# A change to a kernel

A Trainium2 kernel in raw Bass. Each change is traced through the code before it is run; then its result is given, and at the end why.

## The inputs

The reference program's inputs, by name, type and shape:

~~~text
x: float32 [2, 1024, 256]
ctx_1024: float32 [2, 77, 256]
g_xattn: float32 [1]
g_ffn: float32 [1]
L0_xattn_Wq: float32 [256, 256]
L0_xattn_bq: float32 [256]
L0_xattn_Wk: float32 [256, 256]
L0_xattn_bk: float32 [256]
L0_xattn_Wv: float32 [256, 256]
L0_xattn_bv: float32 [256]
L0_ffn_gamma: float32 [256]
L0_ffn_beta: float32 [256]
L0_ffn_router_w: float32 [8, 256]
L0_ffn_W1: float32 [8, 256, 1024]
L0_ffn_W2: float32 [8, 1024, 256]
~~~

## The kernel

This version passes the check below. Parts that the changes do not touch are left out, as marked.

~~~python
from contextlib import ExitStack
import concourse.bass as bass
from concourse import mybir
ALU = mybir.AluOpType
ACT = mybir.ActivationFunctionType
AX = mybir.AxisListType
F32, F16, BF16, I32 = mybir.dt.float32, mybir.dt.float16, mybir.dt.bfloat16, mybir.dt.int32
P = 128
B, S, D = 2, 1024, 256
C = 77
KD = D // P
NT = B * S // P
G = 4
NG = NT // G
E, H = 8, 1024
HC = H // P
CX = C + E
TOP = 2
PAIRS = TOP * NT
GAP = 3
BY_PE = 2
ACT_LANES = 4
OWN = GAP * E
OVER = max(min((TOP * B * S - m * (GAP * P + 1 - P)) // P, m * (B * S // P - GAP)) for m in range(1, E + 1))
TILES = OWN + OVER
EPS = 1e-5
TEMP = 1.5
BETA = 1.0 / D ** 0.5
FILL = [[], [1], [], [], []]
FILL_UPPER = [[1], [2], [], [3], []]
ROUTING_UPPER = []
LATE_LOWER = [[2], [3], [4], [5], [6], [7], [8], [9], [], [10], [11], [], [12], [13], [], [14], [15]]
LATE_UPPER = [[n for n in ns if n not in ROUTING_UPPER + sum(FILL_UPPER, [])] for ns in LATE_LOWER]
W_SCALE, X_SCALE, H_SCALE = 64.0, 16.0, 16.0
CHUNK = KD * H
NW = 2 * E
AHEAD = 3
PEELED = len(LATE_LOWER)
WARM = [12, 2, 8, 12, 4]
UNUSED = TOP * B * S
SURE = 37
BODY = 6
ORDER = list(range(OWN - 6)) + [OWN]
for n in range(6):
    ORDER += [OWN - 6 + n, OWN + 1 + 2 * n, OWN + 2 + 2 * n]
assert len(ORDER) == SURE and sorted(ORDER) == list(range(SURE))
ORDER += range(SURE, TILES)
FIRST_OVER = ORDER.index(OWN)
def own_expert(j):
    return ORDER[j] // GAP if ORDER[j] < OWN else None
def over_no(j):
    return ORDER[j] - OWN
def just_added(j):
    i = j - 1
    while i > 0 and own_expert(i) is not None and own_expert(i) == own_expert(i - 1):
        i -= 1
    return range(i, j)
def gated_attention_moe(nc, x, ctx, g_x, g_f, wq, bq, wk, bk, wv, bv, gamma, beta, router, w1, w2, out):
    with ExitStack() as stack:
        def sb(name, shape, dt=F32):
            return stack.enter_context(nc.sbuf_tensor(name, shape, dt))
        def sem(name):
            return stack.enter_context(nc.semaphore(name))
        u_rows = nc.dram_tensor("u_rows", [B * S, D], F32, kind="Internal").ap()
        z_rows = nc.dram_tensor("z_rows", [B * S + GAP * P, D], F32, kind="Internal").ap()
        w_rows = nc.dram_tensor("w_rows", [UNUSED + GAP * P, 1], F32, kind="Internal").ap()
        ps = stack.enter_context(nc.psum_tensor("ps", [P, 8, 512], F32))
        w = sb("w", [P, AHEAD * CHUNK + NW * 2 * CHUNK], F16)
        w_hi, w_lo = w[:, 0:NW * 2 * CHUNK], w[:, AHEAD * CHUNK:]
        def raw(n):
            return w_lo[:, n * 2 * CHUNK:(n + 1) * 2 * CHUNK].bitcast(F32)
        def half(which, n):
            return which[:, n * 2 * CHUNK:n * 2 * CHUNK + CHUNK]
        never_loaded = w[:, CHUNK:2 * CHUNK].bitcast(F32)
        setup = sb("setup", [P, 3072])
        xs = sb("xs", [P, NT, D])
        arena = sb("arena", [P, 7168])
        def view(start, cols, dt=F32):
            return arena[:, start:start + cols].bitcast(dt) if dt != F32 else arena[:, start:start + cols]
# ... lines 80 to 101 left out
        dstf = view(5780, TILES)
# ... lines 103 to 106 left out
        unused_row = view(6850, -(-TILES // GAP) * GAP)
        zeros = view(7112, GAP)
        pair, src, dst = view(6960, TILES, I32), view(7010, TILES, I32), view(7060, TILES, I32)
        ug = setup[:, 0:4 * D].rearrange("p (s d) -> p s d", s=4)
        gb_row = setup[:, 1024:1024 + 2 * D]
# ... lines 112 to 115 left out
        xh, xl = x_halves[:, :, 0:KD], x_halves[:, :, KD:2 * KD]
        hh = view(1792, 3 * H // 2, F16).rearrange("p (s h) -> p s h", s=3)
        hl = view(3328, 3 * H // 2, F16).rearrange("p (s h) -> p s h", s=3)
        ys = view(4864, 3 * D).rearrange("p (s d) -> p s d", s=3)
        w1_here = xs[:].rearrange("p t d -> p (t d)").bitcast(F16).rearrange("p (b c n) -> p b c n", b=2, c=2)
        ident = sb("ident", [P, P])
        before = sb("before", [P, P], BF16)
        ones_b = sb("ones_b", [P, P], BF16)
        ones_f = sb("ones_f", [P, P])
        lane_no = never_loaded[:, 896:896 + P]
        choice_lane = sb("choice_lane", [P, TOP])
        expert_no = sb("expert_no", [P, G, E])
        ttile_no = sb("ttile_no", [P, NT])
        first_no = sb("first_no", [P, E])
        expo = sb("expo", [P, G])
        vectors = sb("vectors", [P, D + 2 + B * CX])
        bv_sb, g_sb = vectors[:, 0:D], vectors[:, D:D + 2]
        s_bias = vectors[:, D + 2:].rearrange("p (b c) -> p b c", b=B)
        tg = sb("tg", [P, 2])
        cols = sb("cols", [P, KD, 12])
        v_sb = sb("v_sb", [P, B * D])
        gk = sb("gk", [P, KD, B, CX])
        rg = sb("rg", [P, KD, E])
        rgc = gk[:, :, 0, C:CX]
        r_bias = sb("r_bias", [P, E])
# ... lines 141 to 145 left out
        def score_bank(g):
            return ps[:, 2 + 4 * (g % 2), 0:G * CX].rearrange("p (i c) -> p i c", i=G)
# ... lines 148 to 160 left out
        lg = sb("lg", [P, 2, G, E])
        top = sb("top", [P, NT, E])
        top_no = sb("top_no", [P, NT, E], mybir.dt.uint32)
        sel = sb("sel", [P, TOP, NT, E])
        none = sb("none", [P, E], BF16)
        sel_sum = sb("sel_sum", [P, NT * E], BF16)
        edge = sb("edge", [P, E + 1])
        ecnt = sb("ecnt", [P, 4, E])
        ecnt_i = sb("ecnt_i", [P, 2, E], I32)
        slot_w = sb("slot_w", [P, 3])
        etab = sb("etab", [1, TILES + 1], I32)
        smx = never_loaded[:, 864:864 + 2 * NT].rearrange("p (n t) -> p n t", n=2)
        wts = never_loaded[:, 832:832 + TOP * NT].rearrange("p (k t) -> p k t", k=TOP)
        x_in = [sem(f"x_in{g}") for g in range(NG)]
        rows_in, wq_in, wk_in, wv_in, vectors_in = (sem(n) for n in ("rows_in", "wq_in", "wk_in", "wv_in", "vectors_in"))
        x_biased = sem("x_biased")
        w_in = [sem(f"w_in{n}") for n in range(NW)]
        const_made, const_chain, edge_made, pad_written = (
            sem(n) for n in ("const_made", "const_chain", "edge_made", "pad_written"))
        w_hi_made, w_lo_made = sem("w_hi_made"), sem("w_lo_made")
        setup_pe, setup_copied, vectors_made = sem("setup_pe"), sem("setup_copied"), sem("vectors_made")
        ident_made, gates_made, gb16_made = sem("ident_made"), sem("gates_made"), sem("gb16_made")
        stats1, pow1, xn_made = sem("stats1"), sem("pow1"), sem("xn_made")
        x_turned, xT_made = sem("x_turned"), sem("xT_made")
        scored, centred, exped = sem("scored"), sem("centred"), sem("exped")
# ... lines 186 to 195 left out
        lanes_off, act_lanes = sem("lanes_off"), sem("act_lanes")
        at_tile_made, lanes_made, etab_made, codes_made = (
            sem(n) for n in ("at_tile_made", "lanes_made", "etab_made", "codes_made"))
        dve_step = sem("dve_step")
        gathered = [sem(f"gathered{s}") for s in range(4)]
        scattered = [sem(f"scattered{s}") for s in range(3)]
        uT_ready, xf_made, xh_made, x_ready = sem("uT_ready"), sem("xf_made"), sem("xh_made"), sem("x_ready")
        xg_made, xr_made, upper_rows, rows_split, gb_spread, gb_made = (
            sem(n) for n in ("xg_made", "xr_made", "upper_rows", "rows_split", "gb_spread", "gb_made"))
        rows_turned = [sem(f"rows_turned{s}") for s in range(3)]
        h_ready, silu_done = sem("h_ready"), sem("silu_done")
        hh_made, split_done = sem("hh_made"), sem("split_done")
        y_ready, y_out = sem("y_ready"), sem("y_out")
        z_written, weights_made, w_written, dst_made, out_written = (
            sem(n) for n in ("z_written", "weights_made", "w_written", "dst_made", "out_written"))
        weighed = [sem(f"weighed{s}") for s in range(3)]
        w1_in = [sem(f"w1_in{b}") for b in range(2)]
        N_ROWS, N_VECTORS = 6, 3
        N_CONST = 10
        x_view = x.rearrange("b (p i) d -> b p i d", p=P)
        u_view = u_rows.rearrange("(p t) d -> p t d", p=P)
        def group(ap, g):
            return ap[g // 2, :, G * (g % 2):G * (g % 2) + G, :]
        def weight_source(n):
            e = n // 2
            if n % 2 == 0:
                return w1[e].rearrange("(k p) n -> p k n", p=P)
            return w2[e].rearrange("(c p) n -> p c n", p=P)
        def run_tiles(eng, engine, step, drain, more=None):
            for j in range(SURE):
                step(j, j % BODY, j // 3)
            drain(SURE)
            eng.wait_ge(etab_made, 1)
            with eng.If(tiles_used(engine) > SURE):
                if more:
                    more()
                for j in range(SURE, TILES):
                    step(j, j % BODY, j // 3)
                drain(TILES)
        def tiles_used(engine):
            return nc.values_load(etab[0:1, TILES:TILES + 1], engines=(engine,), min_val=0, max_val=TILES,
                                  skip_runtime_bounds_check_because="a count of tiles, which the shapes bound")
        def turned_before(j):
            return sum(1 for i in range(BY_PE, j + 1) if i % 3 == j % 3)
        def late(which, j):
            return which[j] if isinstance(j, int) and j < PEELED else []
        block = stack.enter_context(nc.Block())
        @block.sync
        def _(sp):
            def load_x(g):
                sp.dma_start(xs[:, G * g:G * g + G, :], group(x_view, g)).then_inc(x_in[g], 16)
            load_x(0)
            for w_sb, w, landed in ((wk_sb, wk, wk_in), (wq_sb, wq, wq_in), (wv_sb, wv, wv_in)):
                sp.dma_start(w_sb, w.rearrange("(k p) n -> p k n", p=P)).then_inc(landed, 16)
            load_x(1)
            for g in range(2, NG):
                load_x(g)
            def load_weights(n):
                shape = "p (k n) -> p k n"
                sp.dma_start(raw(n).rearrange(shape, k=KD if n % 2 == 0 else HC), weight_source(n)).then_inc(w_in[n], 16)
            for n in range(NW):
                load_weights(n)
            def turn(j):
                sp.wait_ge(rows_split, j - BY_PE + 1)
                if j >= 3:
                    sp.wait_ge(h_ready, 2 * (j - 2))
                sp.dma_start_transpose(out=x_halves[:, j % 3], in_=halves[:, j % 2]).then_inc(rows_turned[j % 3], 16)
            for j in range(BY_PE, SURE + 2):
                turn(j)
            sp.wait_ge(etab_made, 1)
            with sp.If(tiles_used(mybir.EngineType.SP) > SURE):
                for j in range(SURE + 2, TILES):
                    turn(j)
            def added(n):
                sp.wait_ge(scattered[(n - 1) % 3], 16 * ((n - 1) // 3 + 1))
            sp.wait_ge(etab_made, 1)
            with sp.If(tiles_used(mybir.EngineType.SP) > SURE):
                added(TILES)
            with sp.Else():
                added(SURE)
            sp.dma_start(out.rearrange("b (p i) d -> p b (i d)", p=P),
                         z_rows[0:B * S].rearrange("(p b i) d -> p b (i d)", p=P, b=B)).then_inc(out_written, 16)
            sp.wait_ge(out_written, 16)
        @block.gpsimd
        def _(pool):
            pool.memset(ident[:], 0.0).then_inc(const_chain, 1)
            pool.wait_ge(const_chain, 1)
            pool.affine_select(out=ident[:], in_=ident[:], compare_op=ALU.not_equal, fill=1.0, base=0,
                               pattern=[[-1, P]], channel_multiplier=1).then_inc(ident_made, 1)
            pool.memset(vectors[:], 0.0).then_inc(vectors_made, 1)
            pool.memset(ones_b[:], 1.0).then_inc(warm_made, 1)
            pool.wait_ge(vectors_made, 1)
            pool.dma_start(bv_sb[0:1], bv.unsqueeze(0)).then_inc(vectors_in, 16)
            pool.dma_start(g_sb[0:1, 0:1], g_x.unsqueeze(0)).then_inc(vectors_in, 16)
            pool.dma_start(g_sb[0:1, 1:2], g_f.unsqueeze(0)).then_inc(vectors_in, 16)
            pool.memset(expo[:], -0.5).then_inc(const_made, 1)
            pool.memset(ones_f[:], 1.0).then_inc(const_made, 1)
            pool.wait_ge(const_made, 1)
            def power_x(g):
                pool.wait_ge(stats1, g + 1)
                pool.tensor_tensor(rstd1[:, g % 2], var1[:, g % 2], expo[:], ALU.pow).then_inc(pow1, 1)
                if g >= 2:
                    pool.wait_ge(pow1, g + 1)
                    pool.tensor_tensor(x_bias[:, g % 2], x_bias[:, g % 2], rstd1[:, g % 2], ALU.mult).then_inc(x_biased, 1)
            def power_x2(g):
# ... lines 301 to 310 left out
                pool.wait_ge(res_gated, g + 1)
                pool.tensor_tensor(res_scale[:, 1, g], res_scale[:, 0, g], ones_f[:, 0:G], ALU.add).then_inc(res_coded, 1)
                pool.tensor_tensor(res_scale[:, 2, g], res_scale[:, 0, g], less_mean[:, g], ALU.mult).then_inc(res_coded, 1)
            power_x(0)
            power_x(1)
            pool.memset(edge[:, 0:1], float(P * GAP * (E - 1))).then_inc(edge_made, 1)
            pool.memset(none[:], 0.0).then_inc(none_made, 1)
            pool.memset(zeros, 0.0).then_inc(edge_made, 1)
            pool.wait_ge(edge_made, 2)
            pool.dma_start(w_rows[UNUSED:UNUSED + GAP * P].rearrange("(p i) o -> p (i o)", p=P),
                           zeros).then_inc(pad_written, 16)
            pool.memset(before[:], 1.0).then_inc(const_chain, 1)
            pool.wait_ge(const_chain, 2)
            pool.affine_select(out=before[:], in_=before[:], compare_op=ALU.is_gt, fill=0.0, base=0,
                               pattern=[[1, P]], channel_multiplier=-1).then_inc(const_made, 1)
            def numbers(ap, pattern, base, channel):
                pool.iota(ap, pattern=pattern, base=base, channel_multiplier=channel,
                          allow_small_or_imprecise_dtypes=True).then_inc(const_made, 1)
            numbers(lane_no, [[1, P]], 0, 0)
            numbers(tile_no, [[1, TILES]], 0, 0)
            numbers(first_no[:], [[GAP, E]], -GAP * (E - 1), 0)
            numbers(choice_lane[:], [[NT * P, TOP]], NT, NT)
            numbers(ttile_no[:], [[1, NT]], 0, 0)
            numbers(expert_no[:], [[0, G], [1, E]], 0, 0)
            numbers(unused_row, [[0, -(-TILES // GAP)], [P, GAP]], UNUSED + NT, 1)
            for t in range(NG):
                if t == 0:
                    power_x(2)
                    power_x(3)
                power_x2(t)
            for k in range(TOP):
                pool.wait_ge(at_tile_made, k + 1)
                pool.tensor_tensor(coded[:, k, :, 1], at_tile[:, k],
                                   ttile_no[:].unsqueeze(2).to_broadcast([P, NT, TILES]), ALU.mult).then_inc(codes_made, 1)
            def gather(j):
                col = ORDER[min(j, TILES - 1)]
                pool.indirect_dma_start(out=ug[:, j % 4], out_offset=None, in_=u_rows,
                                        in_offset=bass.IndirectOffsetOnAxis(ap=src[:, col:col + 1], axis=0)
                                        ).then_inc(gathered[j % 4], 16)
            for g in range(NG):
                pool.wait_ge(u_written[g], 16)
            pool.wait_ge(index_made, 1)
            for j in range(4):
                gather(j)
            def weigh(j):
                pool.indirect_dma_start(out=slot_w[:, j % 3:j % 3 + 1], out_offset=None, in_=w_rows,
                                        in_offset=bass.IndirectOffsetOnAxis(ap=pair[:, ORDER[j]:ORDER[j] + 1], axis=0)
                                        ).then_inc(weighed[j % 3], 16)
            pool.wait_ge(uT_ready, 1)
            gather(4)
            pool.wait_ge(pad_written, 16)
            pool.wait_ge(w_written, 16)
            for j in range(3):
                weigh(j)
            pool.wait_ge(z_written, 48)
            pool.wait_ge(dst_made, 1)
            def add_rows(j):
                pool.wait_ge(y_out, j + 1)
                for i in just_added(j) if j > 0 and (own_expert(j) is None or own_expert(j) != own_expert(j - 1)) else ():
                    pool.wait_ge(scattered[i % 3], 16 * (i // 3 + 1))
                pool.indirect_dma_start(out=z_rows, out_offset=bass.IndirectOffsetOnAxis(ap=dst[:, ORDER[j]:ORDER[j] + 1], axis=0),
                                        in_=ys[:, j % 3], in_offset=None, bounds_check=B * S - 1, oob_is_err=False, compute_op=ALU.add).then_inc(scattered[j % 3], 16)
            def rows_of(j):
                if j - 4 < BY_PE:
                    pool.wait_ge(uT_ready, j - 3)
                else:
                    pool.wait_ge(rows_split, j - 3 - BY_PE)
                gather(j)
            for j in (5, 6):
                rows_of(j)
            for j in range(SURE):
                if j + 7 <= SURE + 1:
                    rows_of(j + 7)
                add_rows(j)
                if j + 3 < SURE:
                    weigh(j + 3)
            pool.wait_ge(etab_made, 1)
            with pool.If(tiles_used(mybir.EngineType.Pool) > SURE):
                for j in range(SURE + 2, SURE + 6):
                    rows_of(j)
                for j in range(SURE, SURE + 3):
                    weigh(j)
                for j in range(SURE, TILES):
# ... lines 394 to 396 left out
                    if j + 3 < TILES:
                        weigh(j + 3)
                pool.wait_ge(scattered[(TILES - 1) % 3], 16 * ((TILES - 1) // 3 + 1))
            with pool.Else():
                pool.wait_ge(scattered[(SURE - 1) % 3], 16 * ((SURE - 1) // 3 + 1))
                for j in range(SURE, SURE + 2):
                    pool.wait_ge(gathered[j % 4], 16 * (j // 4 + 1))
        @block.scalar
        def _(act):
            def upper(n):
                act.wait_ge(w_in[n], 16)
                if n >= 2:
                    act.wait_ge(w_lo_made, n - 1)
                act.activation(half(w_hi, n), raw(n), ACT.Copy, scale=W_SCALE).then_inc(w_hi_made, 1)
            def copy(to, of):
                act.activation(to, of, ACT.Copy).then_inc(setup_copied, 1)
            def turned_x(g):
                act.wait_ge(x_turned, g + 1)
                for k in range(KD):
                    act.activation(xT[:, k], ps[:, k], ACT.Copy).then_inc(xT_made, 1)
            def load_rows(to, of):
                act.dma_start(to, of).then_inc(rows_in, 16)
# ... lines 419 to 428 left out
            for k in range(KD):
                act.activation(rg[:, k], cols[:, k, 4:12], ACT.Copy, scale=cols[:, k, 2:3]).then_inc(setup_copied, 1)
            act.wait_ge(setup_pe, 2)
            copy(wqT, ps[:, 4].rearrange("p (m d) -> p m d", m=KD))
# ... lines 433 to 442 left out
            copy(r_bias[:], ps[:, 7, 200:208])
            act.activation(gb16[:], cols[:, :, 2:4], ACT.Copy, scale=X_SCALE).then_inc(gb16_made, 1)
            def norm_x(g):
                act.wait_ge(x_biased, g - 1)
                act.wait_ge(x_turned, g - 1)
                for i in range(G):
                    ins = act.activation(xn[g % 2][:, i], xs[:, G * g + i], ACT.Identity, bias=x_bias[:, g % 2, i:i + 1],
                                         scale=rstd1[:, g % 2, i:i + 1])
                ins.then_inc(xn_made, 1)
            def norm_u(g):
                act.wait_ge(pow2, g + 1)
                if g >= 2:
                    act.wait_ge(u_written[g - 2], 16)
                for i in range(G):
                    ins = act.activation(ub[:, g % 2, i], xs[:, G * g + i], ACT.Identity, bias=u_bias[:, g, i:i + 1],
                                         scale=rstd2[:, 0, g, i:i + 1])
                ins.then_inc(u_made, 1)
            def store_u(g):
                act.wait_ge(u_made, g + 1)
                act.dma_start(u_view[:, G * g:G * g + G, :], ub[:, g % 2]).then_inc(u_written[g], 16)
            def exponentials(g):
                act.wait_ge(centred, g + 1)
                for i in range(G):
                    ins = act.activation(pr[:, g % 2, i], score_bank(g)[:, i, 0:C], ACT.Exp, scale=BETA,
                                         bias=small[:, 0, i:i + 1], accum_out=den[:, g % 2, i:i + 1])
                ins.then_inc(exped, 1)
# ... lines 469 to 474 left out
            for t in range(NG):
                act.wait_ge(p_turned, t + 1)
                act.activation(pT[0:C], ps[0:C, 3], ACT.Copy).then_inc(pT_made, 1)
                if t == 0:
                    act.wait_ge(setup_pe, 6)
# ... lines 480 to 496 left out
                for n in FILL_UPPER[t][:1] if t == 3 else ():
                    upper(n)
                if t >= 1:
                    norm_u(t - 1)
                    store_u(t - 1)
                for n in FILL_UPPER[t] if t < 3 else ():
                    upper(n)
            def residual(g):
                act.wait_ge(res_coded, 2 * g + 2)
                for t in range(G * g, G * g + G):
                    act.activation(xs[:, t], xs[:, t], ACT.Identity, bias=res_scale[:, 2, g, t % G:t % G + 1],
                                   scale=res_scale[:, 1, g, t % G:t % G + 1]).then_inc(res_made, 1)
            def write_z(part):
                act.wait_ge(res_made, part.stop)
                act.dma_start(z_rows[0:B * S].rearrange("(p t) d -> p t d", p=P)[:, part], xs[:, part]).then_inc(z_written, 16)
            act.wait_ge(gb_spread, 1)
            act.activation(gb_row, ps[:, 3], ACT.Copy, scale=X_SCALE).then_inc(gb_made, 1)
            half_nt = slice(0, NT // 2), slice(NT // 2, NT)
            residual(0)
            residual(1)
            norm_u(NG - 1)
            store_u(NG - 1)
            write_z(half_nt[0])
            residual(2)
            residual(3)
            write_z(half_nt[1])
            act.dma_start(z_rows[B * S:B * S + GAP * P].rearrange("(p t) d -> p t d", p=P), xs[:, 0:GAP]).then_inc(z_written, 16)
            for k in range(TOP):
                act.wait_ge(at_tile_made, k + 1)
                act.activation(coded[:, k, :, 0], at_tile[:, k], ACT.Copy, scale=choice_lane[:, k:k + 1]).then_inc(lanes_made, 1)
            act.wait_ge(u_written[NG - 1], 16)
            for n in range(PAIRS - ACT_LANES, PAIRS):
                act.activation(lane_off[:, n - PAIRS + ACT_LANES], lane_no, ACT.Abs, scale=-1.0,
                               bias=slot[:, 2, n:n + 1]).then_inc(lanes_off, 1)
            act.wait_ge(lanes_off, ACT_LANES)
            act.activation(at_lane[:, PAIRS - ACT_LANES:PAIRS], lane_off, ACT.Relu, scale=-1.0,
                           bias=ones_f[:, 0:1]).then_inc(act_lanes, 1)
            for n in ROUTING_UPPER:
                upper(n)
            act.wait_ge(w_centred, 1)
            act.activation(top[:], top[:], ACT.Exp, scale=1.0 / TEMP).then_inc(w_exped, 1)
            def place(j):
                return nc.values_load(etab[0:1, bass.ds(j, 1)] if not isinstance(j, int) else etab[0:1, j:j + 1],
                                      engines=(mybir.EngineType.Activation,), min_val=0, max_val=(E - 1) * 4 * CHUNK,
                                      skip_runtime_bounds_check_because="the table's entries are clamped to the experts")
            def fetch(n):
                if n == 0:
                    act.wait_ge(w_lo_made, NW - 1)
                at = place(OWN + n)
                act.dma_start(w1_here[:, n % 2, 0], w_hi[:, bass.ds(at, CHUNK)]).then_inc(w1_in[n % 2], 16)
                act.dma_start(w1_here[:, n % 2, 1], w_lo[:, bass.ds(at, CHUNK)]).then_inc(w1_in[n % 2], 16)
            def step(j, phase, turn):
                s = phase % 3
# ... lines 550 to 555 left out
                for half in range(2):
                    act.wait_ge(silu_done, j * 2 + (half + 1))
                    if not isinstance(j, int) or j > 2:
                        act.wait_ge(y_ready, j - 2)
                    act.activation(hh[:, s, 512 * half:512 * half + 512], ps[:, 2 + half], ACT.Copy,
                                   scale=H_SCALE).then_inc(hh_made, 1)
                if j == FIRST_OVER - 2:
                    fetch(0)
                    fetch(1)
                if own_expert(j) is None and over_no(j) + 2 < (SURE if j < SURE else TILES) - OWN:
                    fetch(over_no(j) + 2)
                for n in late(LATE_UPPER, j + 1):
                    upper(n)
            act.activation(small[:, 0, 0:1], edge[:, 0:1], ACT.Silu)
            act.wait_ge(weights_made, 1)
            act.dma_start(w_rows[0:UNUSED].rearrange("(k p t) o -> p k (t o)", k=TOP, p=P), wts[:]).then_inc(w_written, 16)
            act.wait_ge(etab_made, 1)
            act.wait_ge(z_written, 48)
            def drain(n):
                pass
            def more():
                for n in (SURE - OWN, SURE - OWN + 1):
                    fetch(n)
            run_tiles(act, mybir.EngineType.Activation, step, drain, more)
        @block.vector
        def _(dve):
            steps = [0]
            def link(ins):
                steps[0] += 1
                ins.then_inc(dve_step, 1)
                dve.wait_ge(dve_step, steps[0])
            def lower(n):
                dve.wait_ge(w_hi_made, n + 1)
                dve.scalar_tensor_tensor(out=half(w_lo, n), in0=raw(n), scalar=W_SCALE, in1=half(w_hi, n),
                                         op0=ALU.mult, op1=ALU.subtract).then_inc(w_lo_made, 1)
            def moments(g, which):
                for i in range(G):
                    ins = dve.bn_stats(stats[:, i], xs[:, G * g + i])
                link(ins)
                for i in range(G):
                    ins = dve.bn_aggr(mv[:, which, g % 2, i], stats[:, i])
                link(ins)
            def variance_x(g):
                dve.wait_ge(x_in[g], 16)
                moments(g, 0)
                dve.tensor_scalar(x_bias[:, g % 2], mv[:, 0, g % 2, :, 0], -1.0, None, ALU.mult)
                dve.tensor_scalar(var1[:, g % 2], mv[:, 0, g % 2, :, 1], EPS, None, ALU.add).then_inc(stats1, 1)
            def norm_x(g):
                if g == 1:
                    dve.wait_ge(setup_pe, 3)
                dve.wait_ge(pow1, g + 1)
                for i in range(G):
                    ins = dve.tensor_scalar(xn[g % 2][:, i], xs[:, G * g + i], mv[:, 0, g % 2, i, 0:1],
                                            rstd1[:, g % 2, i:i + 1], ALU.subtract, ALU.mult)
                ins.then_inc(xn_made, 1)
            def spread_x(g):
                dve.wait_ge(pow1, g + 1)
                link(dve.tensor_tensor(sd1[:, g % 2], var1[:, g % 2], rstd1[:, g % 2], ALU.mult))
            def centre(g):
                dve.wait_ge(scored, g + 1)
                scores = score_bank(g)
                if g >= 2:
                    spread_x(g)
                link(dve.tensor_reduce(small[:, 1], scores[:, :, 0:C], AX.X, ALU.max))
                link(dve.tensor_tensor(lg_x[:, g % 3], scores[:, :, C:CX], sd1[:, g % 2].unsqueeze(2).to_broadcast([P, G, E]),
                                       ALU.mult))
                dve.tensor_scalar(small[:, 0], small[:, 1], -BETA, None, ALU.mult).then_inc(centred, 1)
            def attend(g):
                dve.wait_ge(exped, g + 1)
# ... lines 625 to 638 left out
                dve.tensor_scalar(less_mean[:, g], mean, -1.0, None, ALU.mult)
                dve.tensor_scalar(var2[:, 1, g], var, EPS, None, ALU.add).then_inc(stats2, 1)
                dve.wait_ge(logits_done, g + 1)
                dve.tensor_tensor(lg[:, g % 2], ps[:, 7, 400:400 + G * E].rearrange("p (i e) -> p i e", i=G),
                                  gate[:, g % 2].unsqueeze(2).to_broadcast([P, G, E]), ALU.mult).then_inc(u_logits_read, 1)
            def logits(g):
                dve.wait_ge(u_logits_read, g + 1)
                link(dve.tensor_tensor(lg[:, g % 2], lg[:, g % 2], lg_x[:, g % 3], ALU.add))
                dve.wait_ge(pow2, g + 1)
                link(dve.tensor_tensor(lg[:, g % 2], lg[:, g % 2], rstd2[:, 0, g].unsqueeze(2).to_broadcast([P, G, E]), ALU.mult))
                link(dve.tensor_tensor(lg[:, g % 2], lg[:, g % 2], r_bias[:].unsqueeze(1).to_broadcast([P, G, E]), ALU.add))
            def choose(g):
# ... lines 651 to 661 left out
                dve.tensor_tensor(sel_sum[:, G * E * g:G * E * (g + 1)].rearrange("p (i e) -> p i e", i=G),
                                  sel[:, 0, own], sel[:, 1, own], ALU.add).then_inc(ranked, 1)
            variance_x(0)
            norm_x(0)
# ... lines 666 to 709 left out
            link(dve.tensor_reduce(slot[:, 0], picked.rearrange("p k t e -> p (k t) e"), AX.X, ALU.add))
            link(dve.tensor_tensor(slot_i[:, 0], slot[:, 0], ahead_of_own.rearrange("p k t -> p (k t)"), ALU.add))
            dve.tensor_scalar(slot_i[:, 1], slot_i[:, 0], 7, None, ALU.arith_shift_right)
            link(dve.tensor_scalar(slot_i[:, 2], slot_i[:, 0], P - 1, None, ALU.bitwise_and))
            link(dve.tensor_copy(slot[:, 1:3], slot_i[:, 1:3]))
            tile_of = slot[:, 1].rearrange("p (k t) -> p k t", k=TOP)
            for k in range(TOP):
                ins = dve.tensor_tensor(at_tile[:, k], tile_no.unsqueeze(1).to_broadcast([P, NT, TILES]),
                                        tile_of[:, k].unsqueeze(2).to_broadcast([P, NT, TILES]), ALU.is_equal)
                ins.then_inc(at_tile_made, 1)
            for n in range(0, PAIRS - ACT_LANES, 8):
                m = min(8, PAIRS - ACT_LANES - n)
                if n == 24:
                    dve.wait_ge(u_written[NG - 1], 16)
                dve.tensor_tensor(at_lane[:, n:n + m], lane_no.unsqueeze(1).to_broadcast([P, m, P]),
                                  slot[:, 2, n:n + m].unsqueeze(2).to_broadcast([P, m, P]), ALU.is_equal).then_inc(coded_made, 1)
            dve.wait_ge(coded_out, 1)
            code = ps[:, 7, 256:256 + TILES]
            link(dve.scalar_tensor_tensor(out=dstf, in0=code, scalar=0.0, in1=unused_row[:, 0:TILES],
                                          op0=ALU.is_equal, op1=ALU.mult))
            link(dve.scalar_tensor_tensor(out=pair, in0=code, scalar=float(-NT), in1=dstf, op0=ALU.add, op1=ALU.add))
            dve.tensor_scalar(src, pair, B * S - 1, None, ALU.bitwise_and).then_inc(index_made, 1)
            link(dve.tensor_scalar(slot_i2, pair, 12, 11, ALU.arith_shift_right, ALU.arith_shift_left))
            dve.wait_ge(index_made, 1)
            dve.tensor_tensor(dst, src, slot_i2, ALU.add).then_inc(dst_made, 1)
            link(dve.scalar_tensor_tensor(out=ecnt[0:1, 3], in0=edge[0:1, 1:E + 1], scalar=1.0 / P, in1=first_no[0:1],
                                          op0=ALU.mult, op1=ALU.add))
            link(dve.scalar_tensor_tensor(out=ecmp, in0=tile_no[0:1, 0:OVER].unsqueeze(2).to_broadcast([1, OVER, E]),
                                          scalar=float(-GAP), in1=ecnt[0:1, 3].unsqueeze(1).to_broadcast([1, OVER, E]),
                                          op0=ALU.add, op1=ALU.is_ge))
            link(dve.tensor_reduce(etab_f, ecmp, AX.X, ALU.add))
            dve.tensor_scalar(etab[:, TILES:TILES + 1], ecnt[0:1, 3, E - 1:E], float(OWN + GAP), None, ALU.add)
            dve.tensor_scalar(etab[:, OWN:TILES], etab_f, float(E - 1), float(4 * CHUNK), ALU.min, ALU.mult).then_inc(etab_made, 1)
            link(dve.tensor_copy(smx[:, 0], top[:, :, 0]))
            dve.tensor_tensor(top[:], top[:], smx[:, 0].unsqueeze(2).to_broadcast([P, NT, E]), ALU.subtract).then_inc(w_centred, 1)
            dve.wait_ge(w_exped, 1)
            link(dve.tensor_reduce(smx[:, 1], top[:], AX.X, ALU.add))
            link(dve.reciprocal(smx[:, 0], smx[:, 1]))
            link(dve.tensor_scalar(smx[:, 1], smx[:, 0], tg[:, 1:2], 1.0 / (W_SCALE * H_SCALE), ALU.mult, ALU.mult))
            for k in range(TOP):
                ins = dve.tensor_tensor(wts[:, k], top[:, :, k], smx[:, 1], ALU.mult)
            ins.then_inc(weights_made, 1)
            def prepare(j, s):
                dve.wait_ge(uT_ready, j + 1)
                for k in range(KD):
                    ins = dve.tensor_scalar(xf[:, k], ps[:, 6, k * P:(k + 1) * P], gb16[:, k, 0:1], gb16[:, k, 1:2],
                                            ALU.mult, ALU.add)
                ins.then_inc(xf_made, 1)
                dve.wait_ge(xf_made, j + 1)
                dve.tensor_copy(xh[:, s], xf).then_inc(xh_made, 1)
                dve.wait_ge(xh_made, j + 1)
                dve.tensor_tensor(xl[:, s], xf, xh[:, s], ALU.subtract).then_inc(x_ready, 1)
            def split_rows(j):
                dve.wait_ge(gathered[j % 4], 16 * (j // 4 + 1))
                dve.tensor_tensor(xg, ug[:, j % 4], gb_row[:, 0:D], ALU.mult).then_inc(xg_made, 1)
                dve.wait_ge(xg_made, j - BY_PE + 1)
                dve.tensor_tensor(xr, xg, gb_row[:, D:2 * D], ALU.add).then_inc(xr_made, 1)
                dve.wait_ge(xr_made, j - BY_PE + 1)
                if j - 2 >= BY_PE:
                    dve.wait_ge(rows_turned[(j - 2) % 3], 16 * turned_before(j - 2))
                dve.tensor_copy(halves[:, j % 2, 0:D], xr).then_inc(upper_rows, 1)
                dve.wait_ge(upper_rows, j - BY_PE + 1)
                dve.tensor_tensor(halves[:, j % 2, D:2 * D], xr, halves[:, j % 2, 0:D], ALU.subtract).then_inc(rows_split, 1)
            def evacuate(j, s, turn):
                dve.wait_ge(y_ready, j + 1)
                if not isinstance(turn, int) or turn > 0:
                    dve.wait_ge(scattered[s], turn * 16)
                dve.wait_ge(weighed[s], turn * 16 + 16)
                dve.tensor_scalar(ys[:, s], ps[:, 7, 0:D], slot_w[:, s:s + 1], None, ALU.mult).then_inc(y_out, 1)
            def lower_hidden(j, s):
                for half in range(2):
                    part = slice(512 * half, 512 * half + 512)
                    dve.wait_ge(hh_made, j * 2 + (half + 1))
                    dve.scalar_tensor_tensor(out=hl[:, s, part], in0=ps[:, 2 + half], scalar=H_SCALE, in1=hh[:, s, part],
                                             op0=ALU.mult, op1=ALU.subtract).then_inc(split_done, 1)
# ... lines 785 to 799 left out
            def drain(n):
                evacuate(n - 2, (n - 2) % 3, (n - 2) // 3)
                evacuate(n - 1, (n - 1) % 3, (n - 1) // 3)
            run_tiles(dve, mybir.EngineType.DVE, step, drain)
        @block.tensor
        def _(pe):
            def keep_warm(times, bank):
                for _ in range(times):
                    pe.matmul(ps[:, bank].rearrange("p (n q) -> p n q", n=4), ones_b[:],
                              ones_b[:].unsqueeze(1).to_broadcast([P, 4, P]), start=True, stop=True)
# ... lines 810 to 837 left out
            def turn_x(g):
                pe.wait_ge(xn_made, g + 1)
                for i in range(G):
                    for k in range(KD):
                        ins = pe.transpose(ps[:, k, i * P:(i + 1) * P], xn[g % 2][:, i, k * P:(k + 1) * P], ident[:])
                ins.then_inc(x_turned, 1)
            def score(g):
                if g >= 2:
                    pe.wait_ge(exped, g - 1)
                b = g // 2
                pe.matmul(score_bank(g), ones_f[:], s_bias[:, b].unsqueeze(1).to_broadcast([P, G, CX]), start=True, stop=False)
                pe.wait_ge(xT_made, KD * (g + 1))
                for i in range(G):
                    for k in range(KD):
                        ins = pe.matmul(score_bank(g)[:, i], xT[:, k, i * P:(i + 1) * P],
                                        gk[:, k, b], start=False, stop=(i == G - 1 and k == KD - 1))
                ins.then_inc(scored, 1)
            def turn_p(g):
                pe.wait_ge(exped, g + 1)
                for i in range(G):
                    ins = pe.transpose(ps[0:C, 3, i * P:(i + 1) * P], pr[:, g % 2, i], ident[:])
                ins.then_inc(p_turned, 1)
            def attend(g):
                pe.wait_ge(pT_made, g + 1)
                if g >= 1:
                    pe.wait_ge(x2_made, g)
                for i in range(G):
                    ins = pe.matmul(ps[:, 4 + i // 2, D * (i % 2):D * (i % 2) + D], pT[0:C, i * P:(i + 1) * P],
                                    v_sb[0:C, (g // 2) * D:(g // 2 + 1) * D], start=True, stop=True)
                ins.then_inc(attended, 1)
            def turn_v(b, bank):
                for k in range(KD):
                    ins = pe.transpose(ps[:, bank, k * C:(k + 1) * C], v_sb[0:C, b * D + k * P:b * D + (k + 1) * P], ident[0:C, 0:C])
                ins.then_inc(setup_pe, 1)
            def route_v(b, bank):
                for k in range(KD):
                    ins = pe.matmul(ps[0:C, bank, 320:320 + E], vT[:, k, b], rgc[:, k], start=(k == 0), stop=(k == KD - 1))
                ins.then_inc(setup_pe, 1)
            def route(g):
                if g >= 1:
                    pe.wait_ge(u_logits_read, g)
                for i in range(G):
                    ins = pe.matmul(ps[:, 7, 400 + i * E:400 + (i + 1) * E], pT[0:C, i * P:(i + 1) * P], vr[0:C, g // 2],
                                    start=True, stop=True)
                ins.then_inc(logits_done, 1)
# ... lines 883 to 900 left out
            def values(b, bank):
                for k in range(KD):
                    pe.matmul(ps[0:C, bank, 0:D], ctxT[:, k, b * C:(b + 1) * C], wv_sb[:, k], start=(k == 0), stop=False)
                return pe.matmul(ps[0:C, bank, 0:D], ones_f[:, 0:C], bv_sb, start=False, stop=True)
# ... lines 905 to 941 left out
            def count(t):
                later = NT - t
                ins = pe.matmul(ps[:, 1, (t + 1) * E:(NT + 1) * E].rearrange("p (t e) -> p t e", e=E), ones_b[:],
                                sel_sum[:, t * E:(t + 1) * E].unsqueeze(1).to_broadcast([P, later, E]),
                                start=False, stop=(t == NT - 1))
                return ins
            def rank(t, n):
                pe.matmul(ps[:, 1, t * E:(t + n) * E], before[:], sel_sum[:, t * E:(t + n) * E], start=False, stop=False)
# ... lines 950 to 962 left out
            for n in range(PAIRS):
# ... lines 964 to 967 left out
                if n % NT == 0:
                    pe.wait_ge(codes_made, n // NT + 1)
                    pe.wait_ge(lanes_made, n // NT + 1)
                for c in range(2):
# ... lines 972 to 974 left out
            def turn_rows(j):
                pe.wait_ge(gathered[j % 4], 16 * (j // 4 + 1))
                if j > 0:
                    pe.wait_ge(x_ready, j)
                for k in range(KD):
                    ins = pe.transpose(ps[:, 6, k * P:(k + 1) * P], ug[:, j % 4, k * P:(k + 1) * P], ident[:])
                ins.then_inc(uT_ready, 1)
            def hidden(j, s, between=None):
                if j < BY_PE:
                    pe.wait_ge(x_ready, j + 1)
                else:
                    pe.wait_ge(rows_turned[s], 16 * turned_before(j))
                e = own_expert(j)
                if e is not None:
# ... lines 989 to 1006 left out
            def back(j, s, at):
                pe.wait_ge(split_done, j * 2 + 2)
                pe.wait_ge(w_lo_made, 2 * own_expert(j) + 2 if own_expert(j) is not None else NW)
                if not isinstance(j, int) or j > 0:
                    pe.wait_ge(y_out, j)
                o = ps[:, 7, 0:D]
                for c in range(HC):
                    first = at + (2 * CHUNK + c * D)
                    part = slice(first, first + D) if own_expert(j) is not None else bass.ds(first, D)
                    hi, lo = hh[:, s, c * P:(c + 1) * P], hl[:, s, c * P:(c + 1) * P]
                    pe.matmul(o, hi, w_hi[:, part], start=(c == 0), stop=False)
                    pe.matmul(o, hi, w_lo[:, part], start=False, stop=False)
                    ins = pe.matmul(o, lo, w_hi[:, part], start=False, stop=(c == HC - 1))
                ins.then_inc(y_ready, 1)
            def place(j):
                if own_expert(j) is not None:
                    return 4 * CHUNK * own_expert(j)
                return nc.values_load(etab[0:1, ORDER[j]:ORDER[j] + 1],
                                      engines=(mybir.EngineType.PE,), min_val=0, max_val=(E - 1) * 4 * CHUNK,
                                      skip_runtime_bounds_check_because="the table's entries are clamped to the experts")
            known = {}
            def step(j, phase, turn):
                s = phase % 3
                if j == FIRST_OVER:
                    pe.wait_ge(etab_made, 1)
                at = place(j)
                if j + 1 < BY_PE:
                    hidden(j, s, lambda: turn_rows(j + 1))
                else:
                    hidden(j, s)
                if j not in (0, SURE):
                    back(j - 1, (s + 2) % 3, known["last"])
                known["last"] = at
            keep_warm(WARM[3], 0)
            turn_rows(0)
            keep_warm(WARM[4], 0)
            def drain(n):
                back(n - 1, (n - 1) % 3, place(n - 1))
            run_tiles(pe, mybir.EngineType.PE, step, drain)
_INS = ["x", "ctx_1024", "g_xattn", "g_ffn", "L0_xattn_Wq", "L0_xattn_bq", "L0_xattn_Wk", "L0_xattn_bk",
        "L0_xattn_Wv", "L0_xattn_bv", "L0_ffn_gamma", "L0_ffn_beta", "L0_ffn_router_w", "L0_ffn_W1", "L0_ffn_W2"]
def kernel(**inputs):
    import numpy as _np
    import concourse.bacc as _bacc
    from concourse import mybir as _mybir
    from concourse.bass_utils import run_bass_kernel_spmd as _run
    nc = _bacc.Bacc("TRN2", target_bir_lowering=False, num_devices=1)
    arrays, args = {}, []
    for name in _INS:
        a = _np.ascontiguousarray(inputs[name])
        arrays[f"in_{name}"] = a
        args.append(nc.dram_tensor(f"in_{name}", a.shape, _mybir.dt.from_np(a.dtype), kind="ExternalInput").ap())
    out = nc.dram_tensor("out_0", (B, S, D), F32, kind="ExternalOutput").ap()
# ... lines 1060 to 1063 left out
~~~

## The check

Each version is built for the chip and then run in the instruction-level simulator with its race detector on. The run must end, and the outputs must be finite and agree with the reference within bounds. A version can fail by a data race, a semaphore race, a deadlock, NaN or inf, wrong values, a read of memory that it has not written, or a refusal by the build. The simulator fills memory that was never written with NaN and refuses most reads of bytes that still belong to an earlier tile. The race detector takes semaphore waits and drains, with what follows from them, as order. Queue order serves between TensorE's matmuls and transposes, except in the row-tile case below; on another engine it does not order a compute instruction's write after an earlier compute instruction's read, whatever the distance. It also counts as data races, when nothing orders them, two engines on one PSUM bank and 32-partition quadrant, reads included; two matmuls from different row tiles of one tiling mode into one bank and quadrant; and two Pool instructions in which different Q7 cores both read or both write the same 16 partitions, the cores being counted from each operand's start partition. A wait on an engine's compute instruction covers its earlier compute instructions. Most reads of SBUF or PSUM bytes last written under another tensor's name are refused, padding included.

## Change 1, to the kernel above

~~~diff
--- before.py
+++ after.py
@@ -62,7 +62,6 @@
         def sem(name):
             return stack.enter_context(nc.semaphore(name))
         u_rows = nc.dram_tensor("u_rows", [B * S, D], F32, kind="Internal").ap()
-        z_rows = nc.dram_tensor("z_rows", [B * S + GAP * P, D], F32, kind="Internal").ap()
         w_rows = nc.dram_tensor("w_rows", [UNUSED + GAP * P, 1], F32, kind="Internal").ap()
         ps = stack.enter_context(nc.psum_tensor("ps", [P, 8, 512], F32))
         w = sb("w", [P, AHEAD * CHUNK + NW * 2 * CHUNK], F16)
@@ -125,7 +124,7 @@
         lane_no = never_loaded[:, 896:896 + P]
         choice_lane = sb("choice_lane", [P, TOP])
         expert_no = sb("expert_no", [P, G, E])
-        ttile_no = sb("ttile_no", [P, NT])
+        ttile_no = never_loaded[:, 864:864 + TOP * NT].rearrange("p (k t) -> p k t", k=TOP)
         first_no = sb("first_no", [P, E])
         expo = sb("expo", [P, G])
         vectors = sb("vectors", [P, D + 2 + B * CX])
@@ -170,6 +169,7 @@
         slot_w = sb("slot_w", [P, 3])
         etab = sb("etab", [1, TILES + 1], I32)
         smx = never_loaded[:, 864:864 + 2 * NT].rearrange("p (n t) -> p n t", n=2)
+        wts_turned = never_loaded[0:TOP * NT, 0:P]
         wts = never_loaded[:, 832:832 + TOP * NT].rearrange("p (k t) -> p k t", k=TOP)
         x_in = [sem(f"x_in{g}") for g in range(NG)]
         rows_in, wq_in, wk_in, wv_in, vectors_in = (sem(n) for n in ("rows_in", "wq_in", "wk_in", "wv_in", "vectors_in"))
@@ -206,14 +206,14 @@
         h_ready, silu_done = sem("h_ready"), sem("silu_done")
         hh_made, split_done = sem("hh_made"), sem("split_done")
         y_ready, y_out = sem("y_ready"), sem("y_out")
-        z_written, weights_made, w_written, dst_made, out_written = (
-            sem(n) for n in ("z_written", "weights_made", "w_written", "dst_made", "out_written"))
+        z_written, weights_made, w_written, dst_made, weights_turned, weights_copied = (
+            sem(n) for n in ("z_written", "weights_made", "w_written", "dst_made", "weights_turned", "weights_copied"))
         weighed = [sem(f"weighed{s}") for s in range(3)]
         w1_in = [sem(f"w1_in{b}") for b in range(2)]
         N_ROWS, N_VECTORS = 6, 3
         N_CONST = 10
-        x_view = x.rearrange("b (p i) d -> b p i d", p=P)
-        u_view = u_rows.rearrange("(p t) d -> p t d", p=P)
+        x_view, out_view = (ap.rearrange("b (i p) d -> b p i d", p=P) for ap in (x, out))
+        u_view = u_rows.rearrange("(t p) d -> p t d", p=P)
         def group(ap, g):
             return ap[g // 2, :, G * (g % 2):G * (g % 2) + G, :]
         def weight_source(n):
@@ -268,14 +268,14 @@
                     turn(j)
             def added(n):
                 sp.wait_ge(scattered[(n - 1) % 3], 16 * ((n - 1) // 3 + 1))
+            sp.wait_ge(z_written, 32)
             sp.wait_ge(etab_made, 1)
             with sp.If(tiles_used(mybir.EngineType.SP) > SURE):
-                added(TILES)
+                for n in range(TILES - 2, TILES + 1):
+                    added(n)
             with sp.Else():
-                added(SURE)
-            sp.dma_start(out.rearrange("b (p i) d -> p b (i d)", p=P),
-                         z_rows[0:B * S].rearrange("(p b i) d -> p b (i d)", p=P, b=B)).then_inc(out_written, 16)
-            sp.wait_ge(out_written, 16)
+                for n in range(SURE - 2, SURE + 1):
+                    added(n)
         @block.gpsimd
         def _(pool):
             pool.memset(ident[:], 0.0).then_inc(const_chain, 1)
@@ -329,10 +329,10 @@
             numbers(lane_no, [[1, P]], 0, 0)
             numbers(tile_no, [[1, TILES]], 0, 0)
             numbers(first_no[:], [[GAP, E]], -GAP * (E - 1), 0)
-            numbers(choice_lane[:], [[NT * P, TOP]], NT, NT)
-            numbers(ttile_no[:], [[1, NT]], 0, 0)
+            numbers(choice_lane[:], [[0, TOP]], 1, 1)
+            numbers(ttile_no, [[B * S, TOP], [P, NT]], 0, 0)
             numbers(expert_no[:], [[0, G], [1, E]], 0, 0)
-            numbers(unused_row, [[0, -(-TILES // GAP)], [P, GAP]], UNUSED + NT, 1)
+            numbers(unused_row, [[0, -(-TILES // GAP)], [P, GAP]], UNUSED + 1, 1)
             for t in range(NG):
                 if t == 0:
                     power_x(2)
@@ -341,7 +341,7 @@
             for k in range(TOP):
                 pool.wait_ge(at_tile_made, k + 1)
                 pool.tensor_tensor(coded[:, k, :, 1], at_tile[:, k],
-                                   ttile_no[:].unsqueeze(2).to_broadcast([P, NT, TILES]), ALU.mult).then_inc(codes_made, 1)
+                                   ttile_no[:, k].unsqueeze(2).to_broadcast([P, NT, TILES]), ALU.mult).then_inc(codes_made, 1)
             def gather(j):
                 col = ORDER[min(j, TILES - 1)]
                 pool.indirect_dma_start(out=ug[:, j % 4], out_offset=None, in_=u_rows,
@@ -362,14 +362,15 @@
             pool.wait_ge(w_written, 16)
             for j in range(3):
                 weigh(j)
-            pool.wait_ge(z_written, 48)
+            pool.wait_ge(z_written, 32)
             pool.wait_ge(dst_made, 1)
             def add_rows(j):
                 pool.wait_ge(y_out, j + 1)
                 for i in just_added(j) if j > 0 and (own_expert(j) is None or own_expert(j) != own_expert(j - 1)) else ():
                     pool.wait_ge(scattered[i % 3], 16 * (i // 3 + 1))
-                pool.indirect_dma_start(out=z_rows, out_offset=bass.IndirectOffsetOnAxis(ap=dst[:, ORDER[j]:ORDER[j] + 1], axis=0),
-                                        in_=ys[:, j % 3], in_offset=None, bounds_check=B * S - 1, oob_is_err=False, compute_op=ALU.add).then_inc(scattered[j % 3], 16)
+                pool.indirect_dma_start(out=out.rearrange("b s d -> (b s) d"), out_offset=bass.IndirectOffsetOnAxis(ap=dst[:, ORDER[j]:ORDER[j] + 1], axis=0),
+                                        in_=ys[:, j % 3], in_offset=None, bounds_check=B * S - 1, oob_is_err=False,
+                                        compute_op=ALU.add).then_inc(scattered[j % 3], 16)
             def rows_of(j):
                 if j - 4 < BY_PE:
                     pool.wait_ge(uT_ready, j - 3)
@@ -506,21 +507,20 @@
                 for t in range(G * g, G * g + G):
                     act.activation(xs[:, t], xs[:, t], ACT.Identity, bias=res_scale[:, 2, g, t % G:t % G + 1],
                                    scale=res_scale[:, 1, g, t % G:t % G + 1]).then_inc(res_made, 1)
-            def write_z(part):
+            def write_z(b):
+                part = slice(NT // 2 * b, NT // 2 * (b + 1))
                 act.wait_ge(res_made, part.stop)
-                act.dma_start(z_rows[0:B * S].rearrange("(p t) d -> p t d", p=P)[:, part], xs[:, part]).then_inc(z_written, 16)
+                act.dma_start(out_view[b], xs[:, part]).then_inc(z_written, 16)
             act.wait_ge(gb_spread, 1)
             act.activation(gb_row, ps[:, 3], ACT.Copy, scale=X_SCALE).then_inc(gb_made, 1)
-            half_nt = slice(0, NT // 2), slice(NT // 2, NT)
             residual(0)
             residual(1)
             norm_u(NG - 1)
             store_u(NG - 1)
-            write_z(half_nt[0])
+            write_z(0)
             residual(2)
             residual(3)
-            write_z(half_nt[1])
-            act.dma_start(z_rows[B * S:B * S + GAP * P].rearrange("(p t) d -> p t d", p=P), xs[:, 0:GAP]).then_inc(z_written, 16)
+            write_z(1)
             for k in range(TOP):
                 act.wait_ge(at_tile_made, k + 1)
                 act.activation(coded[:, k, :, 0], at_tile[:, k], ACT.Copy, scale=choice_lane[:, k:k + 1]).then_inc(lanes_made, 1)
@@ -567,10 +567,12 @@
                 for n in late(LATE_UPPER, j + 1):
                     upper(n)
             act.activation(small[:, 0, 0:1], edge[:, 0:1], ACT.Silu)
-            act.wait_ge(weights_made, 1)
-            act.dma_start(w_rows[0:UNUSED].rearrange("(k p t) o -> p k (t o)", k=TOP, p=P), wts[:]).then_inc(w_written, 16)
+            act.wait_ge(weights_turned, 1)
+            act.activation(wts_turned, ps[0:TOP * NT, 7, 256:256 + P], ACT.Copy).then_inc(weights_copied, 1)
+            act.wait_ge(weights_copied, 1)
+            act.dma_start(w_rows[0:UNUSED].rearrange("(n p) o -> n (p o)", p=P), wts_turned).then_inc(w_written, 16)
             act.wait_ge(etab_made, 1)
-            act.wait_ge(z_written, 48)
+            act.wait_ge(z_written, 32)
             def drain(n):
                 pass
             def more():
@@ -727,7 +729,7 @@
             code = ps[:, 7, 256:256 + TILES]
             link(dve.scalar_tensor_tensor(out=dstf, in0=code, scalar=0.0, in1=unused_row[:, 0:TILES],
                                           op0=ALU.is_equal, op1=ALU.mult))
-            link(dve.scalar_tensor_tensor(out=pair, in0=code, scalar=float(-NT), in1=dstf, op0=ALU.add, op1=ALU.add))
+            link(dve.scalar_tensor_tensor(out=pair, in0=code, scalar=-1.0, in1=dstf, op0=ALU.add, op1=ALU.add))
             dve.tensor_scalar(src, pair, B * S - 1, None, ALU.bitwise_and).then_inc(index_made, 1)
             link(dve.tensor_scalar(slot_i2, pair, 12, 11, ALU.arith_shift_right, ALU.arith_shift_left))
             dve.wait_ge(index_made, 1)
@@ -1040,6 +1042,8 @@
             keep_warm(WARM[3], 0)
             turn_rows(0)
             keep_warm(WARM[4], 0)
+            pe.wait_ge(weights_made, 1)
+            pe.transpose(ps[0:TOP * NT, 7, 256:256 + P], wts.rearrange("p k t -> p (k t)"), ident[:]).then_inc(weights_turned, 1)
             def drain(n):
                 back(n - 1, (n - 1) % 3, place(n - 1))
             run_tiles(pe, mybir.EngineType.PE, step, drain)
~~~

### Trace

1. The hunks, in order.
 - Hunk 1: the DRAM tensor `z_rows` is removed.
 - Hunk 2: `ttile_no` moves to `never_loaded[:, 864:896]` and takes shape [P, TOP, NT].
 - Hunk 3: new `wts_turned = never_loaded[0:32, 0:128]`.
 - Hunk 4: `out_written` goes; `weights_turned` and `weights_copied` come. `x_view`, `out_view` and `u_view` use a tile-major row order.
 - Hunk 5: SP waits `z_written` 32 and the last three scatters; the final copy is gone.
 - Hunk 6: iota numbers for `choice_lane`, `ttile_no` and `unused_row`.
 - Hunk 7: the coded multiply uses `ttile_no[:, k]`.
 - Hunk 8: Pool waits 32 and scatters into `out`.
 - Hunk 9: `write_z` writes `out_view[b]`; the tail DMA is gone.
 - Hunk 10: ACT copies the turned weights from bank 7 and stores them; waits 32.
 - Hunk 11: `pair` subtracts 1.
 - Hunk 12: PE waits `weights_made`, then transposes `wts` into bank 7, columns 256:384.

2. Row numbering. `group(x_view, g)` with "b (i p) d" puts token b*1024 + i*128 + p at xs[p, 8b + i]. With t = 8b + i this is flat row t*128 + p. `u_rows` as "(t p) d -> p t d" gives the same row. `out_view[b]` fed from `xs[:, 8*b:8*b+8]` gives flat row b*1024 + i*128 + p again. Checks: g=0, i=0, p=5 is row 5; g=2, i=1 is t=9 and row 1152+p, which is batch 1, i=1; g=3, i=3 is t=15, row 1920+p. The batch of a group stays g//2, so attention still picks the right context. The three views agree.

3. Codes. Old: `choice_lane` = 16 + 16p + 2048k and `ttile_no` = t, less 16. New: pattern `[[0, TOP]]`, base 1, channel 1 gives 1 + p; `[[B * S, TOP], [P, NT]]` gives 2048k + 128t. The sum less one is 2048k + 128t + p, so `src = pair & 2047` is 128t + p, as step 2 needs. The smallest real code is 1, so `is_equal` to 0 still marks only empty slots. If the left-out `coded` is 16-bit, is the split exact? 1..128 fits 8 significant bits, and 128*(16k+t) is at most 128*31, so both halves are exact even in bf16.

4. Empty slots. `unused_row` is 4097 + 128g + p, less 1 gives 4096 + 128g + p, at most 4479; `w_rows` has 4096 + 384 = 4480 rows, the last 384 zeroed by the `pad_written` DMA. `src` becomes 128g + p, a legal gather row. `slot_i2` is (pair >> 12) << 11 = 2048, so `dst` is 2048 or more.

5. Does that `dst` run outside `out`, which now has exactly 2048 rows? `bounds_check=B * S - 1, oob_is_err=False` was already there and drops every index above 2047. The extra rows of `z_rows` were therefore never scattered to. The access stays inside `out`.

6. Scatter order on `out`. `write_z(0)` and `write_z(1)` give `z_written` 16 + 16 = 32, and Pool waits 32, the full sum of both DMAs, before `add_rows(0)`. The Trainium skill's DMA page warns that an accumulate reads its destination early, so earlier writes must have completed; 32 covers all 2048 rows. Between experts, `just_added` keeps its waits; inside one expert's run each token occurs once. No accumulate meets an unwritten row.

7. Removed waits. The tail DMA read `xs[:, 0:3]`; it is gone, and 48 becomes 32 on Pool and ACT consistently. ACT's 32 still precedes `fetch`, which writes `w1_here` over `xs`, so both output stores have finished reading. SP waits for n = 35, 36, 37: tile indices 34, 35, 36, slots 1, 2, 0, values 192, 192, 208. TILES: OVER is 26 (m=2: min(27, 26)), TILES 50; indices 47, 48, 49 give slots 2, 0, 1 and 256, 272, 272. All are reachable, and earlier turns of each slot were awaited by `evacuate`.

8. `ttile_no` over `smx`: both are columns 864:896 of `w`. Pool reads `ttile_no[:, 1]` for the last time in the multiply that raises `codes_made` to 2. DVE first writes `smx[:, 0]` after `dve.wait_ge(coded_out, 1)`. PE waits `codes_made` 2 at n = 16, before the end of its 32 pairs. The increment line of `coded_out` is left out, but `code` needs all pairs, so the wait must follow n = 31. Pool's read is ordered before DVE's write. Bytes keep the name `w`; the iota is still one of ten `const_made` increments (`expo`, `ones_f`, `before`, seven numbers).

9. `wts_turned`. `never_loaded` is w columns 2048:4096. `w_hi` halves use chunks 0, 2, 4...; raw loads and `w_lo` halves begin at chunk 3. Chunk 1 is touched by none. Columns 0:128 do not meet 832:1024. ACT writes them, waits `weights_copied`, then issues the DMA, whose read is [32, 128]. Other slices of this chunk may stand in left-out lines; none printed conflicts.

10. The transpose. `wts.rearrange("p k t -> p (k t)")` is [128, 32] fp32, `ident` is [128, 128] fp32, the output [32, 128] fp32, 512 bytes in one bank. Legal for TensorE. Row n = 16k + t, column p; stored to "(n p) o" it lands at 2048k + 128t + p, the value of `pair`. `weights_made` sits on the last k's product and covers the first.

11. Bank 7, quadrant 0. DVE's reads of `code` are linked and come before `weights_made`, so PE's write follows them. ACT reads after `weights_turned`. Can PE's `back(0)`, writing `ps[:, 7, 0:D]`, overlap that read? `back(0)` waits `split_done` 2, which needs `hh_made` 2, and ACT raises `hh_made` only after its own `act.wait_ge(weights_copied, 1)`. The read has completed. DVE's next bank 7 access is `evacuate(0)`, after `y_ready`. Accumulation flags: no group is open in bank 7 there, and `back` opens with `start=(c == 0)`. Clean on the printed lines; the body of `hidden` is partly left out.

12. Is there a cycle through PE's new wait? `weights_made` needs `w_exped`, which ACT gives after `w_centred`, a DVE increment following `coded_out`; PE gave that earlier. `turn_rows(0)` needs `gathered[0]`, from Pool after `index_made` and `u_written`, both before. ACT then waits `weights_turned` with the exp already issued. Pool's `w_written` wait follows `gather(4)`, which needs only `uT_ready` 1, raised by `turn_rows(0)` before the new wait. DVE raises `weights_made` before its tile loop. The chain runs forward only.

13. Weighing: rows, codes, weights and output use one numbering. The riskiest new access is ACT's read of bank 7 against `back(0)`, closed by `act.wait_ge(weights_copied, 1)` ahead of `hh_made`. What remains is unseen use of `never_loaded` columns 0:128. The forecast is that the version passes.

Verdict before the run: it passes the check (chance of passing: 85 in 100).

### Result

The version failed with a semaphore race.

~~~text
SemaphoreRace: The program ends on core 0 but no engine of the core is ordered after these semaphore increments. Wait for each on core 0 before the program ends (a plain Pool drain also waits for Pool's own DMAs):
  semaphore $200 rows_turned1: SP (I-181) (incremented it to 192)
  semaphore $201 rows_turned2: SP (I-184) (incremented it to 208)
~~~

## Trying a fix

The message names two end-of-program increments that nothing is ordered after: `rows_turned1` at 192 and `rows_turned2` at 208, both from SP. SP calls `turn(j)` for j = 2 to 38. Slot 1 gets j = 4, 7, ..., 37, twelve increments or 192; slot 2 gets j = 2, 5, ..., 38, thirteen or 208. These are the look-ahead transposes 37 and 38. When `tiles_used` does not exceed `SURE`, PE stops at tile 36 and no `hidden` waits for them. Before the change the later output DMA from SP and `sp.wait_ge(out_written, 16)` covered them through ring order; Hunk 5 removed both. The added waits cover `scattered` and `z_written` only. The repair can wait for both full counts on the short path. SP's `Else` fits, since on the long path `hidden(37)` and `hidden(38)` consume them.

~~~diff
--- before.py
+++ after.py
@@ -277,4 +277,6 @@
                 for n in range(SURE - 2, SURE + 1):
                     added(n)
+                for j in range(SURE, SURE + 2):
+                    sp.wait_ge(rows_turned[j % 3], 16 * turned_before(j))
         @block.gpsimd
         def _(pool):
~~~

`turned_before(37)` is 12 and `turned_before(38)` is 13, so the new waits ask for exactly 192 and 208, the last values each slot reaches on this path. Both transposes are issued earlier by SP and need only `rows_split` and `h_ready` counts from work already under way, so no cycle arises. Pool's `Else` already waits for the matching gathers. The remaining risk is a wrong value or an unseen use of `never_loaded` that this end-of-program message hid. Chance of passing: 88 in 100.

The patched version passed the check.

The run confirms that waits for 192 and 208 in SP's `Else` close the message; the patched version was not run on a chip. The patch cures the fault and gives up nothing of the change. The same waits could stand right after SP's loop over `range(BY_PE, SURE + 2)`. That `rows_split` reaches 37 and `h_ready` reaches 72 on the short path, which `turn(38)` needs, rests on left-out lines; the passing run bears it out. No run tested another hunk alone.

## Why change 1 failed

A DMA must be awaited before the program ends, by a wait on its own semaphore, by one that is ordered after its increments or, for Pool's own DMAs, by a plain Pool drain, even if nobody reads what it writes. The Trainium skill's DMA page gives the full completion count as the proof that the data has landed. The scatter waits concern Pool's DMAs and say nothing of SP's last two.

Before the change the final copy stood behind the transposes. The same page makes a completion increment a strongly ordered write, which lands after every earlier write of its DMA engine; that is likely what let one wait cover them.

Harm on a chip is unclear. On the short path the last two turns write only SBUF scratch that nobody reads, and they probably land before the last scatter.

The trace in hindsight. Step 7 went wrong. It set out the removed waits, but listed the tail DMA's 48 and the three scatter values and never asked what `sp.wait_ge(out_written, 16)` had also been ordering. It checked that the new waits are reachable, not that they cover every DMA still open at the end. Step 13 was then false in naming unseen use of `never_loaded` columns 0:128 as what remained. Step 8 also has a slip without effect here: columns 864:896 are those of `never_loaded`, not of `w`.

The printed code showed it. `turn` runs to `SURE + 2` while `run_tiles` steps to `SURE`. Pool has the same two-tile overrun and closes it in its own `Else`: `for j in range(SURE, SURE + 2): pool.wait_ge(gathered[j % 4], 16 * (j // 4 + 1))`. SP had no counterpart.

Of the deciding steps, 2 to 6 and the scatter values in step 7 hold, and the patched version keeps those lines.

To carry over. When a change removes the last awaited DMA of an engine, list every earlier DMA of that engine, prefetches past the loop's end included, and any other DMA that only the removed wait covered, and find for each a wait that covers it, directly or through order, before the program ends on every branch.
